# Tail of the transposed-product pipeline: the `turned` buffer folded into `passing`, ScalarE high splits of even and odd groups interleaved, and the VectorE transposes moved ahead

A Trainium2 kernel in raw Bass, reviewed for correctness before it was run.

## The reference

~~~python
import numpy as np
import jax
import jax.numpy as jnp
def _softmax(x, axis=-1):
    return jax.nn.softmax(x, axis=axis)
def _gelu(x):
    return jax.nn.gelu(x, approximate=True)
def _silu(x):
    return jax.nn.silu(x)
def _sigmoid(x):
    return jax.nn.sigmoid(x)
def _layernorm(x, axis=-1, eps=1e-05):
    m = jnp.mean(x, axis=axis, keepdims=True)
    v = jnp.var(x, axis=axis, keepdims=True)
    return (x - m) / jnp.sqrt(v + eps)
def _scatter_add(tgt, idx, src, axis=0):
    return tgt.at[idx].add(src)
def _segment_sum(src, seg, n):
    return jax.ops.segment_sum(src, seg, n)
kernel_name = 'mk_adj_resnorm_d1_adj_r2_a5696c'
def setup_inputs(seed: int=0):
    np.random.seed(seed)
    _w = jnp.asarray
    def _rec_inputs():
        import jax
        import jax.numpy as jnp
        _gk = jax.random.key(seed)
        x = -0.0005207 + 1.001 * jax.random.normal(jax.random.fold_in(_gk, 1), (4096, 128), jnp.float32)
        _a = jax.random.bernoulli(jax.random.fold_in(_gk, 2), 0.000488281, (4096, 4096))
        _a = jnp.logical_or(_a, jnp.swapaxes(_a, -1, -2))
        _a = jnp.logical_or(_a, jnp.eye(4096, dtype=bool))
        _af = _a.astype(jnp.float32)
        _af = _af * jax.random.uniform(jax.random.fold_in(_gk, 3), (4096, 4096), jnp.float32, 0.05, 5.41998)
        adj = _af
        return (x, adj)
    x, adj = _rec_inputs()
    def _L0_gnn_setup():
        import jax, jax.numpy as jnp
        import numpy as np
        N = 4096
        C = 128
        key = jax.random.key(seed)
        k1, k2, k3 = jax.random.split(key, 3)
        x = jax.random.normal(k1, (N, C), dtype=jnp.float32)
        evals = jax.random.uniform(k2, (N,), dtype=jnp.float32)
        evecs = jax.random.normal(k3, (N, N), dtype=jnp.float32)
        t = jnp.ones((1,), dtype=jnp.float32)
        return {'x': x, 'evals': evals, 'evecs': evecs, 't': t}
    _L0_gnn_all = _L0_gnn_setup()
    _L0_gnn_in = {k: v for k, v in _L0_gnn_all.items() if k in ('evals', 't')}
    del _L0_gnn_all
    return {'x': x, 'adj': adj, 'L0_gnn_evals': _L0_gnn_in['evals'], 'L0_gnn_t': _L0_gnn_in['t']}
def reference(x, adj, L0_gnn_evals, L0_gnn_t):
    import jax
    import jax.numpy as jnp
    def _L0_gnn_ref(x, evals, evecs, t):
        import jax, jax.numpy as jnp
        import numpy as np
        N = 4096
        C = 128
        t_eff = jnp.clip(t[0], 1e-08, None)
        x_spec = jnp.einsum('nk,nc->kc', evecs, x)
        coefs = jnp.exp(-evals * t_eff)[:, None]
        out = jnp.einsum('nk,kc->nc', evecs, coefs * x_spec)
        return out
    x = _layernorm(x + _L0_gnn_ref(x, L0_gnn_evals, adj, L0_gnn_t), axis=-1)
    return x
_drawn_inputs = setup_inputs
def setup_inputs(seed=0):
    import zlib
    import numpy as np
    out = dict(_drawn_inputs(seed))
    spreads = {}
    factors = {}
    for name, (base, spread) in spreads.items():
        noise = np.random.default_rng([zlib.crc32(name.encode()), seed]).standard_normal(out[name].shape)
        drawn = base * np.exp(spread * noise) if base else spread * noise
        out[name] = jnp.asarray(drawn.astype(out[name].dtype))
    for name, factor in factors.items():
        out[name] = (out[name] * factor).astype(out[name].dtype)
    return out
~~~

## The kernel before

This version passed the check below.

~~~python
from contextlib import ExitStack
import concourse.bass as bass
from concourse import mybir
F32 = mybir.dt.float32
F32R = mybir.dt.float32r
ALU = mybir.AluOpType
ACT = mybir.ActivationFunctionType
P = 128
Q = 32
W = 512
U = W // P
BUFFERS = 4
KEPT = 8
PASSING = 2
TURN = 16
EPS = 1e-5
T_MIN = 1e-8
def heat_layernorm(nc: bass.Bass, x: bass.AP, adj: bass.AP, evals: bass.AP, t: bass.AP, out: bass.AP):
    N, C = x.shape
    G = N // W
    B = N // W
    GROUPS = B * G
    TILES = GROUPS * U
    LAG = G + 1
    KT = N // P
    TURNS = (GROUPS - LAG) // TURN
    TT = TURN * U
    LEAD = LAG * U
    TAIL = TILES - LEAD
    assert C == P and N % W == 0 and TURN == 2 * G == 2 * KEPT and B % 2 == 0 and LAG % 2 == 1
    def rows(a, g):
        if g % 2 == 0:
            return a.rearrange("(g p u) c -> g p u c", p=P, u=U)[g]
        return a.rearrange("(g u p) c -> g p u c", p=P, u=U)[g]
    adj_by_quadrant = adj.rearrange("(g m r) k -> g r m k", r=Q, m=W // Q)
    with ExitStack() as ctx:
        def sb(name, shape, dt=F32):
            return ctx.enter_context(nc.sbuf_tensor(name, shape, dt))
        def sem(name):
            return ctx.enter_context(nc.semaphore(name))
        kept = sb("kept", [P, KEPT, U, W])
        passing = sb("passing", [P, PASSING, U, W])
        again = sb("again", [P, PASSING, W // Q, P])
        turned = sb("turned", [P, U, W])
        x_hi = sb("x_hi", [P, G, U, C], F32R)
        x_lo = sb("x_lo", [P, G, U, C], F32R)
        acc = sb("acc", [P, G, W])
        a_hi = sb("a_hi", [P, BUFFERS, W], F32R)
        a_lo = sb("a_lo", [P, BUFFERS, W], F32R)
        at_hi = sb("at_hi", [P, BUFFERS, W], F32R)
        at_lo = sb("at_lo", [P, BUFFERS, W], F32R)
        y_sb = sb("y_sb", [P, 2, W])
        s_hi = sb("s_hi", [P, 2, 2, U, C], F32R)
        s_lo = sb("s_lo", [P, 2, 2, U, C], F32R)
        ident = sb("ident", [P, P])
        evals_sb = sb("evals_sb", [KT, 2, P])
        t_sb = sb("t_sb", [KT, 1])
        neg_t = sb("neg_t", [KT, 1])
        coef_rows = sb("coef_rows", [KT, 2, P])
        coef = sb("coef", [P, 2, KT])
        eps_sb = sb("eps_sb", [P, 1])
        stats = sb("stats", [P, U, 6])
        mean_var = sb("mean_var", [P, 2, U, 2])
        std = sb("std", [P, 2, U])
        rstd = sb("rstd", [P, 2, U])
        shift = sb("shift", [P, 2, U])
        y_ps = ctx.enter_context(nc.psum_tensor("y_ps", [P, 2, W], F32))
        o_ps = ctx.enter_context(nc.psum_tensor("o_ps", [P, 2, W], F32))
        at_ps = ctx.enter_context(nc.psum_tensor("at_ps", [P, U, W], F32))
        x_loaded = [sem(f"x_loaded{g}") for g in range(G)]
        kept_loaded = [sem(f"kept_loaded{k}") for k in range(KEPT)]
        passing_loaded = [sem(f"passing_loaded{k}") for k in range(PASSING)]
        again_loaded = [sem(f"again_loaded{k}") for k in range(PASSING)]
        spectrum_loaded = sem("spectrum_loaded")
        out_stored = sem("out_stored")
        ident_zeroed = sem("ident_zeroed")
        ident_ready = sem("ident_ready")
        t_ready = sem("t_ready")
        eps_ready = sem("eps_ready")
        coef_rows_ready = sem("coef_rows_ready")
        coef_transposed = sem("coef_transposed")
        coef_ready = sem("coef_ready")
        x_hi_ready = sem("x_hi_ready")
        x_lo_ready = sem("x_lo_ready")
        x_transposed = sem("x_transposed")
        a_hi_ready = sem("a_hi_ready")
        a_lo_ready_dve = sem("a_lo_ready_dve")
        a_lo_ready_pool = sem("a_lo_ready_pool")
        first_done = sem("first_done")
        at_transposed = sem("at_transposed")
        at_turned = sem("at_turned")
        at_hi_ready = sem("at_hi_ready")
        at_lo_ready_dve = sem("at_lo_ready_dve")
        at_lo_ready_pool = sem("at_lo_ready_pool")
        second_done = sem("second_done")
        acc_written = sem("acc_written")
        y_copied = sem("y_copied")
        y_transposed = sem("y_transposed")
        s_scaled = sem("s_scaled")
        s_hi_ready = sem("s_hi_ready")
        s_ready = sem("s_ready")
        rows_transposed = sem("rows_transposed")
        stats_ready = sem("stats_ready")
        mean_var_ready = sem("mean_var_ready")
        std_ready = sem("std_ready")
        rstd_ready = sem("rstd_ready")
        shift_ready = sem("shift_ready")
        rows_ready = sem("rows_ready")
        def adj_tile(n):
            i = n // U
            return kept[:, i // 2 % KEPT, n % U] if i % 2 == 0 else passing[:, i // 2 % PASSING, n % U]
        def own(m):
            return m // U // 2 * U + m % U + 1
        def odd(m):
            return m // U % 2 == 1
        def on_pool(m):
            return m >= TAIL and odd(m)
        def pool_count(m):
            return sum(on_pool(k) for k in range(TAIL, m + 1))
        def at_tile(m):
            return turned[:, m % U] if on_pool(m) else at_ps[:, m % U]
        def at_hi_tile(m):
            return (a_hi if m >= TAIL and (m - TAIL) // BUFFERS % 2 == 0 else at_hi)[:, m % BUFFERS]
        def at_lo_tile(m):
            return (a_lo if m >= TAIL and (m - TAIL) // BUFFERS % 2 == 0 else at_lo)[:, m % BUFFERS]
        def finished(i):
            return i - LAG - 1 - (GROUPS - G)
        def s_made(i):
            return [(i // G - 1, i % G)] if i % G < 2 and G <= i <= GROUPS + 1 else []
        out_rows = [kept[:, 0:2].rearrange("p k u w -> p (k u) w")[:, g] for g in range(G)]
        block = ctx.enter_context(nc.Block())
        @block.sync
        def _(sp):
            def load_kept(i, turn=0):
                sp.dma_start(kept[:, i // 2 % KEPT], rows(adj, i % G)[:, :, bass.ts(turn * 2 + i // G, W)]
                             ).then_inc(kept_loaded[i // 2 % KEPT], 16)
            def load_passing(i, turn=0):
                sp.dma_start(passing[:, i // 2 % PASSING], rows(adj, i % G)[:, :, bass.ts(turn * 2 + i // G, W)]
                             ).then_inc(passing_loaded[i // 2 % PASSING], 16)
            def load_again(j, turn=0):
                for b in range(U):
                    columns = bass.ds(turn * (2 * W) + (j // G * W + b * P), P)
                    sp.dma_start(again[b * Q:(b + 1) * Q, j // 2 % PASSING], adj_by_quadrant[j % G, :, :, columns]
                                 ).then_inc(again_loaded[j // 2 % PASSING], 16)
            def step(i, turn=0):
                j = i - LAG
                if i % 2 == 1:
                    if 0 <= j and i + 7 < GROUPS:
                        sp.wait_ge(at_transposed, turn * (TT // 2) + own(j * U + U - 1))
                        load_kept(i + 7, turn)
                    if i + 4 < GROUPS:
                        sp.wait_ge(first_done, turn * TT + (i + 1) * U)
                        load_passing(i + 4, turn)
                elif 0 <= j and j + 4 < GROUPS:
                    sp.wait_ge(at_turned, turn * (TT // 2) + own(j * U + U - 1))
                    load_again(j + 4, turn)
            for i in range(LAG + 6):
                if i < G:
                    sp.dma_start(acc[:, i].rearrange("p (u c) -> p u c", u=U), rows(x, i)).then_inc(x_loaded[i], 16)
                if i % 2 == 0:
                    load_kept(i)
                elif i < 4:
                    load_passing(i)
                elif i <= LAG + 2:
                    step(i - 4)
                if i == LAG + 1:
                    load_again(1)
                if i == LAG + 3:
                    load_again(3)
            with sp.Fori(0, TURNS) as turn:
                for i in range(LAG, LAG + TURN):
                    step(i, turn)
            for i in range(LAG + TURNS * TURN, GROUPS + LAG):
                step(i)
            for g in range(G):
                sp.wait_ge(rows_ready, U * (g + 1))
                sp.dma_start(rows(out, g), out_rows[g].rearrange("p (u c) -> p u c", u=U)).then_inc(out_stored, 16)
            sp.wait_ge(out_stored, 16 * G)
        @block.gpsimd
        def _(pool):
            pool.memset(ident[:], 0.0).then_inc(ident_zeroed, 1)
            pool.wait_ge(ident_zeroed, 1)
            pool.affine_select(out=ident[:], in_=ident[:], compare_op=ALU.not_equal, fill=1.0, base=0,
                               pattern=[[-1, P]], channel_multiplier=1).then_inc(ident_ready, 1)
            pool.dma_start(evals_sb[:, 0], evals.rearrange("(k p) -> k p", p=P)).then_inc(spectrum_loaded, 16)
            for b in range(B):
                pool.dma_start(evals_sb[b * U:(b + 1) * U, 1].rearrange("k (b c) -> k b c", c=Q),
                              evals[b * W:(b + 1) * W].rearrange("(b k c) -> k b c", k=U, c=Q)
                              ).then_inc(spectrum_loaded, 16)
            pool.dma_start(t_sb[:], t.rearrange("(a b) -> a b", a=1).to_broadcast([KT, 1])).then_inc(spectrum_loaded, 16)
            def split_low(n, turn=0):
                pool.wait_ge(a_hi_ready, turn * TT + (n + 1))
                pool.tensor_tensor(a_lo[:, n % BUFFERS], adj_tile(n), a_hi[:, n % BUFFERS].bitcast(F32),
                                   ALU.subtract).then_inc(a_lo_ready_pool, 1)
            with pool.Fori(0, TURNS) as turn:
                for n in range(LEAD, LEAD + TT):
                    split_low(n, turn)
            for n in range(LEAD + TURNS * TT, TILES):
                split_low(n)
            for m in range(TAIL, TILES):
                if on_pool(m):
                    pool.wait_ge(at_hi_ready, m + 1)
                    pool.tensor_tensor(at_lo_tile(m), turned[:, m % U], at_hi_tile(m).bitcast(F32),
                                       ALU.subtract).then_inc(at_lo_ready_pool, 1)
        @block.scalar
        def _(act):
            def split_high(n, turn=0):
                i = n // U
                if n % U == 0 and i % 2 == 0:
                    act.wait_ge(kept_loaded[i // 2 % KEPT], turn * 16 + 16 * (i // 2 // KEPT + 1))
                if n % U == 0 and i % 2 == 1:
                    act.wait_ge(passing_loaded[i // 2 % PASSING],
                                turn * (16 * TURN // 2 // PASSING) + 16 * (i // 2 // PASSING + 1))
                if n >= BUFFERS:
                    act.wait_ge(first_done, turn * TT + (n + 1 - BUFFERS))
                act.activation(a_hi[:, n % BUFFERS], adj_tile(n), ACT.Copy).then_inc(a_hi_ready, 1)
            def split_high_transposed(m, turn=0):
                if odd(m):
                    act.wait_ge(at_turned, turn * (TT // 2) + own(m))
                    act.wait_ge(second_done, turn * TT + (m + 1 - (2 * BUFFERS if m >= TAIL else BUFFERS)))
                else:
                    act.wait_ge(at_transposed, turn * (TT // 2) + own(m))
                if TAIL <= m < TAIL + BUFFERS:
                    act.wait_ge(first_done, m + 1 - TAIL + TILES - BUFFERS)
                act.activation(at_hi_tile(m), at_tile(m), ACT.Copy).then_inc(at_hi_ready, 1)
            def copy_y(b, turn=0):
                act.wait_ge(first_done, turn * TT + G * U * (b + 1))
                if b >= 1:
                    act.wait_ge(s_ready, turn * 4 + 2 * b)
                act.activation(y_sb[:, 0], y_ps[:, b % 2], ACT.Copy).then_inc(y_copied, 1)
                act.activation(y_sb[:, 1].rearrange("p (k b c) -> p k b c", k=U, c=Q),
                               y_ps[:, b % 2].rearrange("p (b k c) -> p k b c", k=U, c=Q), ACT.Copy).then_inc(y_copied, 1)
            def split_s_high(b, order, turn=0):
                act.wait_ge(s_scaled, turn * 4 + (2 * b + order + 1))
                if b >= 2:
                    act.wait_ge(second_done, turn * TT + G * U * (b - 1))
                act.activation(s_hi[:, b % 2, order], y_sb[:, order].rearrange("p (u c) -> p u c", u=U), ACT.Copy).then_inc(s_hi_ready, 1)
            def deviation(g):
                act.wait_ge(mean_var_ready, g + 1)
                if g >= 2:
                    act.wait_ge(rstd_ready, g - 1)
                act.activation(std[:, g % 2], mean_var[:, g % 2, :, 1], ACT.Sqrt, bias=eps_sb[:]).then_inc(std_ready, 1)
            def normalise(g, u):
                act.wait_ge(shift_ready, g + 1)
                act.activation(out_rows[g][:, u * C:(u + 1) * C], y_ps[:, g % 2, u * C:(u + 1) * C], ACT.Identity,
                               scale=rstd[:, g % 2, u:u + 1], bias=shift[:, g % 2, u:u + 1]).then_inc(rows_ready, 1)
            def step(i, turn=0):
                j = i - LAG
                for u in range(U):
                    if i < GROUPS:
                        split_high(i * U + u, turn)
                    for b, order in s_made(i):
                        if order == 0 and u == 2:
                            copy_y(b, turn)
                    if j >= 0:
                        split_high_transposed(j * U + u, turn)
                    for b, order in s_made(i - 1):
                        if u == 1:
                            split_s_high(b, order, turn)
                    if u == 1 and finished(i) >= 1:
                        deviation(finished(i) - 1)
                    if u == 3 and finished(i) >= 1:
                        normalise(finished(i) - 1, 0)
                    if u < 3 and finished(i) >= 2:
                        normalise(finished(i) - 2, u + 1)
            for g in range(G):
                act.wait_ge(x_loaded[g], 16)
                act.activation(x_hi[:, g], acc[:, g].rearrange("p (u c) -> p u c", u=U), ACT.Copy).then_inc(x_hi_ready, 1)
                step(g)
                act.wait_ge(x_transposed, g + 1)
                act.wait_ge(x_lo_ready, g + 1)
                act.activation(acc[:, g], at_ps[:, g % U], ACT.Copy).then_inc(acc_written, 1)
            act.wait_ge(spectrum_loaded, 16 * (B + 2))
            act.wait_ge(t_ready, 1)
            act.activation(coef_rows[:], evals_sb[:], ACT.Exp, scale=neg_t[:]).then_inc(coef_rows_ready, 1)
            step(G)
            with act.Fori(0, TURNS) as turn:
                for i in range(LAG, LAG + TURN):
                    step(i, turn)
            act.wait_ge(eps_ready, 1)
            for i in range(LAG + TURNS * TURN, GROUPS + LAG):
                step(i)
            for u in range(1, U):
                normalise(G - 3, u)
            for g in (G - 2, G - 1):
                deviation(g)
                for u in range(U):
                    normalise(g, u)
        @block.vector
        def _(dve):
            dve.memset(eps_sb[:], EPS).then_inc(eps_ready, 1)
            def split_low(n):
                dve.wait_ge(a_hi_ready, n + 1)
                dve.tensor_tensor(a_lo[:, n % BUFFERS], adj_tile(n), a_hi[:, n % BUFFERS].bitcast(F32),
                                  ALU.subtract).then_inc(a_lo_ready_dve, 1)
            def turn_tile(m, turn=0):
                j = m // U
                if m % U == 0:
                    dve.wait_ge(again_loaded[j // 2 % PASSING],
                                turn * (16 * U * TURN // 2 // PASSING) + 16 * U * (j // 2 // PASSING + 1))
                if not on_pool(m):
                    dve.wait_ge(at_lo_ready_dve, turn * TT + (m - U + 1 - pool_count(m - U)))
                k = m % U
                dve.transpose(at_tile(m).rearrange("p (m r) -> p m r", r=Q),
                              again[:, j // 2 % PASSING, :, k * Q:(k + 1) * Q]).then_inc(at_turned, 1)
            def split_low_transposed(m, turn=0):
                dve.wait_ge(at_hi_ready, turn * TT + (m + 1))
                dve.tensor_tensor(at_lo_tile(m), at_tile(m),
                                  at_hi_tile(m).bitcast(F32), ALU.subtract).then_inc(at_lo_ready_dve, 1)
            def accumulate(j, turn=0):
                dve.wait_ge(second_done, turn * TT + U * (j + 1))
                dve.tensor_tensor(acc[:, j % G], o_ps[:, j % 2], acc[:, j % G], ALU.add).then_inc(acc_written, 1)
            def scale_s(b, order, turn=0):
                dve.wait_ge(y_transposed, turn * 4 + (2 * b + order + 1))
                c = coef[:, order, bass.ds(turn * (2 * U) + b * U, U)].unsqueeze(2).to_broadcast([P, U, C])
                dve.tensor_tensor(y_sb[:, order].rearrange("p (u c) -> p u c", u=U),
                                  y_ps[:, b % 2].rearrange("p (u c) -> p u c", u=U), c, ALU.mult).then_inc(s_scaled, 1)
            def split_s_low(b, order, turn=0):
                dve.wait_ge(s_hi_ready, turn * 4 + (2 * b + order + 1))
                dve.tensor_tensor(s_lo[:, b % 2, order], y_sb[:, order].rearrange("p (u c) -> p u c", u=U),
                                  s_hi[:, b % 2, order].bitcast(F32), ALU.subtract).then_inc(s_ready, 1)
            def statistics(g):
                dve.wait_ge(rows_transposed, g + 1)
                for u in range(U):
                    dve.bn_stats(stats[:, u], y_ps[:, g % 2, u * C:(u + 1) * C]).then_inc(stats_ready, 1)
                dve.wait_ge(stats_ready, U * (g + 1))
                if g >= 2:
                    dve.wait_ge(std_ready, g - 1)
                for u in range(U):
                    last = dve.bn_aggr(mean_var[:, g % 2, u], stats[:, u])
                last.then_inc(mean_var_ready, 1)
            def shift_and_scale(g):
                dve.wait_ge(std_ready, g + 1)
                if g >= 2:
                    dve.wait_ge(rows_ready, U * (g - 1))
                dve.reciprocal(rstd[:, g % 2], std[:, g % 2]).then_inc(rstd_ready, 1)
                dve.wait_ge(rstd_ready, g + 1)
                dve.scalar_tensor_tensor(shift[:, g % 2], mean_var[:, g % 2, :, 0], -1.0, rstd[:, g % 2],
                                         ALU.mult, ALU.mult).then_inc(shift_ready, 1)
            def tile_step(i, u, turn=0):
                j = i - LAG
                m = j * U + u
                for b, order in s_made(i):
                    if u == 3:
                        scale_s(b, order, turn)
                for b, order in s_made(i - 1):
                    if u == 0:
                        split_s_low(b, order, turn)
                if u == 0 and finished(i) >= 1:
                    shift_and_scale(finished(i) - 1)
                if u == 3 and finished(i) >= 0:
                    statistics(finished(i))
                if j >= 0 and m + 2 < TILES and not on_pool(m + 2):
                    split_low_transposed(m + 2, turn)
                if j >= 0 and m + 4 < TILES and odd(m + 4):
                    turn_tile(m + 4, turn)
            def step(i, turn=0):
                for u in range(1, U):
                    tile_step(i, u, turn)
                tile_step(i + 1, 0, turn)
                if i >= LAG:
                    accumulate(i - LAG, turn)
            for g in range(G):
                dve.wait_ge(x_hi_ready, g + 1)
                dve.tensor_tensor(x_lo[:, g], acc[:, g].rearrange("p (u c) -> p u c", u=U),
                                  x_hi[:, g].bitcast(F32), ALU.subtract).then_inc(x_lo_ready, 1)
                for n in range(g * U, (g + 1) * U):
                    split_low(n)
            dve.wait_ge(spectrum_loaded, 16 * (B + 2))
            dve.tensor_scalar(neg_t[:], t_sb[:], T_MIN, -1.0, ALU.max, ALU.mult).then_inc(t_ready, 1)
            for n in range(G * U, LEAD):
                split_low(n)
            dve.wait_ge(coef_transposed, 1)
            dve.tensor_copy(coef[:].rearrange("p o k -> p (o k)"), o_ps[:, 0, 0:2 * KT]).then_inc(coef_ready, 1)
            dve.wait_ge(coef_ready, 1)
            for u in range(U):
                tile_step(G, u)
            split_low_transposed(0)
            split_low_transposed(1)
            tile_step(LAG, 0)
            with dve.Fori(0, TURNS) as turn:
                for i in range(LAG, LAG + TURN):
                    step(i, turn)
            for i in range(LAG + TURNS * TURN, GROUPS + LAG):
                step(i)
            statistics(G - 1)
            shift_and_scale(G - 1)
        @block.tensor
        def _(pe):
            pe.wait_ge(ident_ready, 1)
            def transpose_tiles(m):
                for u in range(U):
                    last = pe.transpose(at_ps[:, m % U, u * P:(u + 1) * P],
                                        kept[:, m // U // 2 % KEPT, u, m % U * P:(m % U + 1) * P], ident[:])
                last.then_inc(at_transposed, 1)
            def first_product(n, turn=0):
                i, y = n // U, y_ps[:, n // U // G % 2]
                g, u = i % G, n % U
                first, end = g == 0 and u == 0, g == G - 1 and u == U - 1
                hi, lo = a_hi[:, n % BUFFERS], a_lo[:, n % BUFFERS]
                pe.wait_ge(a_hi_ready, turn * TT + (n + 1))
                if first and i // G >= 2:
                    pe.wait_ge(s_scaled, turn * 4 + 2 * (i // G - 1))
                pe.matmul(y, x_hi[:, g, u], hi, start=first, stop=False)
                pe.matmul(y, x_lo[:, g, u], hi, start=False, stop=False)
                if n < LEAD:
                    pe.wait_ge(a_lo_ready_dve, n + 1)
                else:
                    pe.wait_ge(a_lo_ready_pool, turn * TT + (n + 1 - LEAD))
                pe.matmul(y, x_hi[:, g, u], lo, start=False, stop=end).then_inc(first_done, 1)
            def second_product(m, turn=0):
                j, k, o = m // U, m % U, o_ps[:, m // U % 2]
                s_h, s_l = s_hi[:, j // G % 2, j % 2, k], s_lo[:, j // G % 2, j % 2, k]
                hi, lo = at_hi_tile(m), at_lo_tile(m)
                if k == 0:
                    if j % G < 2:
                        pe.wait_ge(s_ready, turn * 4 + (2 * (j // G) + j % G + 1))
                    pe.wait_ge(acc_written, turn * TURN + (G + j - 1))
                pe.wait_ge(at_hi_ready, turn * TT + (m + 1))
                pe.matmul(o, s_h, hi, start=k == 0, stop=False)
                pe.matmul(o, s_l, hi, start=False, stop=False)
                if on_pool(m):
                    pe.wait_ge(at_lo_ready_pool, pool_count(m))
                elif m >= TAIL:
                    pe.wait_ge(at_lo_ready_dve, m + 1 - pool_count(m))
                else:
                    pe.wait_ge(at_lo_ready_dve, turn * TT + (m + 1))
                pe.matmul(o, s_h, lo, start=False, stop=k == U - 1).then_inc(second_done, 1)
            def transpose_y(b, order, turn=0):
                pe.wait_ge(y_copied, turn * 4 + 2 * (b + 1))
                if order == 1:
                    pe.wait_ge(s_scaled, turn * 4 + (2 * b + 1))
                for k in range(U):
                    last = pe.transpose(y_ps[:, b % 2, k * C:(k + 1) * C], y_sb[:, order, k * P:(k + 1) * P], ident[:])
                last.then_inc(y_transposed, 1)
            def transpose_rows(g):
                pe.wait_ge(acc_written, GROUPS + g + 1)
                if g >= 2:
                    pe.wait_ge(rows_ready, U * (g - 1))
                for u in range(U):
                    last = pe.transpose(y_ps[:, g % 2, u * C:(u + 1) * C], acc[:, g, u * P:(u + 1) * P], ident[:])
                last.then_inc(rows_transposed, 1)
            def step(i, turn=0):
                j = i - LAG
                for u in range(U):
                    m = j * U + u
                    if j >= 0 and m + 3 < TILES and not odd(m + 3):
                        transpose_tiles(m + 3)
                    if i < GROUPS:
                        first_product(i * U + u, turn)
                    for b, order in s_made(i):
                        if u == 1:
                            transpose_y(b, order, turn)
                    if j >= 0:
                        second_product(m, turn)
                    if u == 1 and finished(i) >= 0:
                        transpose_rows(finished(i))
            for g in range(G):
                pe.wait_ge(x_loaded[g], 16)
                if g >= U:
                    pe.wait_ge(acc_written, g - U + 1)
                for u in range(U):
                    last = pe.transpose(at_ps[:, g % U, u * P:(u + 1) * P], acc[:, g, u * C:(u + 1) * C], ident[:])
                last.then_inc(x_transposed, 1)
                pe.wait_ge(x_lo_ready, g + 1)
                step(g)
            pe.wait_ge(coef_rows_ready, 1)
            for order in range(2):
                last = pe.transpose(o_ps[:, 0, order * KT:(order + 1) * KT], coef_rows[:, order],
                                    ident[0:KT, 0:KT])
            last.then_inc(coef_transposed, 1)
            step(G)
            pe.wait_ge(acc_written, G)
            for m in range(3):
                transpose_tiles(m)
            with pe.Fori(0, TURNS) as turn:
                for i in range(LAG, LAG + TURN):
                    step(i, turn)
            for i in range(LAG + TURNS * TURN, GROUPS + LAG):
                step(i)
            transpose_rows(G - 1)
def kernel(x, adj, L0_gnn_evals, L0_gnn_t):
    import numpy as np
    from concourse import bacc
    from concourse.bass_utils import run_bass_kernel_spmd
    nc = bacc.Bacc("TRN2", target_bir_lowering=False, num_devices=1)
    given = {"x": x, "adj": adj, "evals": L0_gnn_evals, "t": L0_gnn_t}
    arrays = {name: np.ascontiguousarray(a) for name, a in given.items()}
    ins = [nc.dram_tensor(name, a.shape, mybir.dt.from_np(a.dtype), kind="ExternalInput").ap()
           for name, a in arrays.items()]
    out = nc.dram_tensor("out", arrays["x"].shape, F32, kind="ExternalOutput").ap()
    heat_layernorm(nc, *ins, out)
    return run_bass_kernel_spmd(nc, [arrays], core_ids=[0]).results[0]["out"]
~~~

## The change

The separate `turned` buffer is dropped. In the tail, after the first product no longer needs the `passing` slots, VectorE's 32-row transposes for the Pool path land in `passing` instead, which saves SBUF. ScalarE now rounds the tail's even and odd tiles in alternation, so that the slower Pool subtraction of an odd group starts one group earlier. `hi_count` translates a tile number into its place in the new order, and odd tiles of the tail are turned five tiles ahead instead of four so that they are ready sooner.

~~~diff
--- before.py
+++ after.py
@@ -40,9 +40,8 @@
             return ctx.enter_context(nc.semaphore(name))
         kept = sb("kept", [P, KEPT, U, W])
         passing = sb("passing", [P, PASSING, U, W])
         again = sb("again", [P, PASSING, W // Q, P])
-        turned = sb("turned", [P, U, W])
         x_hi = sb("x_hi", [P, G, U, C], F32R)
         x_lo = sb("x_lo", [P, G, U, C], F32R)
         acc = sb("acc", [P, G, W])
         a_hi = sb("a_hi", [P, BUFFERS, W], F32R)
@@ -108,18 +107,28 @@
         rows_ready = sem("rows_ready")
         def adj_tile(n):
             i = n // U
             return kept[:, i // 2 % KEPT, n % U] if i % 2 == 0 else passing[:, i // 2 % PASSING, n % U]
+        def hi_order(j):
+            if j * U <= TAIL:
+                return [[j * U + u] for u in range(U)]
+            return [[j * U + u, (j + 1) * U + u] if j % 2 == 0 else [] for u in range(U)]
+        def hi_count(m):
+            if m < TAIL + U:
+                return m + 1
+            return m // (2 * U) * (2 * U) + 2 * (m % U) + 1 + odd(m)
         def own(m):
             return m // U // 2 * U + m % U + 1
         def odd(m):
             return m // U % 2 == 1
         def on_pool(m):
             return m >= TAIL and odd(m)
         def pool_count(m):
             return sum(on_pool(k) for k in range(TAIL, m + 1))
+        def turned_tile(m):
+            return passing[:, (m // U // 2 + 1) % PASSING, m % U]
         def at_tile(m):
-            return turned[:, m % U] if on_pool(m) else at_ps[:, m % U]
+            return turned_tile(m) if on_pool(m) else at_ps[:, m % U]
         def at_hi_tile(m):
             return (a_hi if m >= TAIL and (m - TAIL) // BUFFERS % 2 == 0 else at_hi)[:, m % BUFFERS]
         def at_lo_tile(m):
             return (a_lo if m >= TAIL and (m - TAIL) // BUFFERS % 2 == 0 else at_lo)[:, m % BUFFERS]
@@ -198,10 +207,10 @@
             for n in range(LEAD + TURNS * TT, TILES):
                 split_low(n)
             for m in range(TAIL, TILES):
                 if on_pool(m):
-                    pool.wait_ge(at_hi_ready, m + 1)
-                    pool.tensor_tensor(at_lo_tile(m), turned[:, m % U], at_hi_tile(m).bitcast(F32),
+                    pool.wait_ge(at_hi_ready, hi_count(m))
+                    pool.tensor_tensor(at_lo_tile(m), turned_tile(m), at_hi_tile(m).bitcast(F32),
                                        ALU.subtract).then_inc(at_lo_ready_pool, 1)
         @block.scalar
         def _(act):
             def split_high(n, turn=0):
@@ -252,9 +261,10 @@
                     for b, order in s_made(i):
                         if order == 0 and u == 2:
                             copy_y(b, turn)
                     if j >= 0:
-                        split_high_transposed(j * U + u, turn)
+                        for m in hi_order(j)[u]:
+                            split_high_transposed(m, turn)
                     for b, order in s_made(i - 1):
                         if u == 1:
                             split_s_high(b, order, turn)
                     if u == 1 and finished(i) >= 1:
@@ -298,14 +308,18 @@
                 if m % U == 0:
                     dve.wait_ge(again_loaded[j // 2 % PASSING],
                                 turn * (16 * U * TURN // 2 // PASSING) + 16 * U * (j // 2 // PASSING + 1))
                 if not on_pool(m):
-                    dve.wait_ge(at_lo_ready_dve, turn * TT + (m - U + 1 - pool_count(m - U)))
+                    dve.wait_ge(at_lo_ready_dve, turn * TT + (m - U + 1))
+                elif m < TAIL + 4 * U:
+                    dve.wait_ge(first_done, TILES - (2 * U if m < TAIL + 2 * U else 0))
+                else:
+                    dve.wait_ge(at_lo_ready_pool, pool_count(m - 4 * U))
                 k = m % U
                 dve.transpose(at_tile(m).rearrange("p (m r) -> p m r", r=Q),
                               again[:, j // 2 % PASSING, :, k * Q:(k + 1) * Q]).then_inc(at_turned, 1)
             def split_low_transposed(m, turn=0):
-                dve.wait_ge(at_hi_ready, turn * TT + (m + 1))
+                dve.wait_ge(at_hi_ready, turn * TT + hi_count(m))
                 dve.tensor_tensor(at_lo_tile(m), at_tile(m),
                                   at_hi_tile(m).bitcast(F32), ALU.subtract).then_inc(at_lo_ready_dve, 1)
             def accumulate(j, turn=0):
                 dve.wait_ge(second_done, turn * TT + U * (j + 1))
@@ -351,10 +365,11 @@
                 if u == 3 and finished(i) >= 0:
                     statistics(finished(i))
                 if j >= 0 and m + 2 < TILES and not on_pool(m + 2):
                     split_low_transposed(m + 2, turn)
-                if j >= 0 and m + 4 < TILES and odd(m + 4):
-                    turn_tile(m + 4, turn)
+                ahead = 4 if m + 4 < TAIL + U else 5
+                if j >= 0 and m + ahead < TILES and odd(m + ahead):
+                    turn_tile(m + ahead, turn)
             def step(i, turn=0):
                 for u in range(1, U):
                     tile_step(i, u, turn)
                 tile_step(i + 1, 0, turn)
@@ -415,9 +430,9 @@
                 if k == 0:
                     if j % G < 2:
                         pe.wait_ge(s_ready, turn * 4 + (2 * (j // G) + j % G + 1))
                     pe.wait_ge(acc_written, turn * TURN + (G + j - 1))
-                pe.wait_ge(at_hi_ready, turn * TT + (m + 1))
+                pe.wait_ge(at_hi_ready, turn * TT + hi_count(m))
                 pe.matmul(o, s_h, hi, start=k == 0, stop=False)
                 pe.matmul(o, s_l, hi, start=False, stop=False)
                 if on_pool(m):
                     pe.wait_ge(at_lo_ready_pool, pool_count(m))
~~~

## The check

The check is the build for the chip, then a run in the instruction-level simulator with its race detector on. The run must end, and the outputs must be finite and agree with the reference within bounds. The ways it can end:

A. it passes
B. a data race: two accesses to the same memory (SBUF, PSUM or DRAM) that nothing orders, a PSUM bank conflict among them
C. a semaphore race: a wait that different increments can meet, or an increment or clear that is not ordered with a wait and can change what the wait sees
D. deadlock or hang: instructions wait on each other for ever, whether the build finds the cycle, the simulator stops, or the run times out
E. NaN or inf turns up in an output or on the way
F. wrong values: finite, but they differ from the reference by more than the check allows
G. a read of memory that was never written or still holds another tile's data, or an access out of bounds
H. the build refuses the kernel: no space, an operand or instruction that the hardware rules do not allow, or a check of the builder such as low-precision accumulation
I. the chip stops the program with an error

## The review, before the run

Constants: U=4, G=8, GROUPS=64, TILES=256, LAG=9, LEAD=36, TAIL=220 (group j=55). The `Fori` loops cover j=0..47. The changed behaviour is all in the unrolled part, j≥55.

**Reuse of `passing`.** `turned_tile` gives slot 0 to j=55, slot 1 to 57, slot 0 to 59, slot 1 to 61 and slot 0 to 63.
- Slot 0 last held group 61 and slot 1 held group 63. `TILES - (2 * U if m < TAIL + 2 * U else 0)` gives `first_done` ≥ 248 for j=55 and ≥ 256 for j=57, which are the right ends. `first_done` implies the Pool and ScalarE reads, because PE waits on `a_lo_ready_pool`.
- Later reuse waits for `pool_count(m - 4 * U)`. Pool itself waited for ScalarE's read of the tile. Safe.
- The last `load_passing` is group 63, and ScalarE has waited for it. No DMA is left in flight.

**`at_ps`.** Dropping `pool_count(m - U)` for non-Pool turns changes nothing: only odd groups are turned, so m<220 there and the count was 0. PE's writes follow `second_product(m-4)` in program order. Safe.

**`a_hi`/`at_hi` reuse in the tail.** Odd groups use `a_hi`, guarded for group 55 by `first_done` ≥ m + 1 - TAIL + TILES - BUFFERS and from group 57 on by `second_done` ≥ m-7. Even groups use `at_hi`, guarded through `at_transposed` and PE order. Safe.

**`hi_count` against `hi_order`.** Positions 1..224 are m=0..223. Group 56 then gives 224, 228, 225, 229, 226, 230, 227, 231 at positions 225..232. `hi_count` yields 225 for m=224, 226 for 228, 227 for 225 and 228 for 229. The arithmetic is consistent.

**Coverage of turns.** Targets up to 223 come from m≤219 with `ahead` 4. Targets 228..231 come from m=223..226 with `ahead` 5. None is skipped or doubled.

**Order of waits between VectorE and ScalarE: the least trusted place.** A VectorE tile step runs `split_low_transposed(m + 2, turn)` first and `turn_tile(m + ahead, turn)` after it. Take `tile_step(64, 3)`, m=223:
1. `scale_s(7, 0)` can proceed: `copy_y(7)` precedes hi(222) on ScalarE, and PE transposes y in its step 64.
2. `split_low_transposed(225)` waits for `at_hi_ready` ≥ `hi_count(225)` = 224 + 2 + 1 = 227.
3. Only then does `turn_tile(228)` run, since 223 + 5 = 228.

ScalarE in step 65 runs hi(224), which is increment 225, then hi(228), then hi(225), which is increment 227. For hi(228), `act.wait_ge(at_turned, turn * (TT // 2) + own(m))` needs own(228) = 28·4 + 0 + 1 = 113. Odd groups 1..55 supply 28·4 = 112. Increment 113 is `turn_tile(228)`, which stands behind VectorE's wait for 227.

VectorE therefore holds at `at_hi_ready` ≥ 227 with 225 reached, and ScalarE holds at `at_turned` ≥ 113 with 112 reached. Each engine's stream is in order, so neither wait can be passed. No other engine increments either semaphore.

The rest then stops. PE waits at `second_product(224)` for `s_ready` ≥ 15, which is `split_s_low(7, 0)` in VectorE's next tile step. Pool waits at m=228 for `at_hi_ready` ≥ 226. Sync waits for `rows_ready`.

In the old order, hi(225) came directly after hi(224) and did not depend on tile 228, so a lookahead of four was enough. With the interleaved order, 228 has to be turned before the wait of `split_low_transposed(225)`. A lookahead of five misses that by one position within a tile step. The same pattern would recur at m=231 (233 against 236) and later.

**Numerics and build.** The splits and products are unchanged, the VectorE transpose writes fp32 SBUF of the same shape, and SBUF use falls. Nothing ahead of m=223 gives a race or a bad read.

Chances: A 4, B 3, C 1, D 89, E 0, F 1, G 1, H 1, I 0.

Forecast: D.

## The result

The version deadlocked.

~~~text
DeadlockException: Deadlock detected!
simulate(): machine quiescent with 18 timeline(s) still parked — deadlock:
  core 0 I-1691: parked on SemWait { wait: SyncWait { sync_type: semaphore, id: 137, ant_name: Some("at_turned"), wait_mode: sem_ge_imm, wait_value: Some(113), wait_reg: None }, receive_overhead_ns: 4 }
  core 0 I-2512: parked on SemWait { wait: SyncWait { sync_type: semaphore, id: 138, ant_name: Some("at_hi_ready"), wait_mode: sem_ge_imm, wait_value: Some(227), wait_reg: None }, receive_overhead_ns: 7 }
  core 0 I-2514: parked on DeviceAcquire { device: Engine { engine: DVE, component: WAIT_STAGE }, role: OTHER, parts: DeviceParts { mask: 65535, mode: 0 } }
  core 0 I-430: parked on SemWait { wait: SyncWait { sync_type: semaphore, id: 137, ant_name: Some("at_turned"), wait_mode: sem_ge_imm, wait_value: Some(116), wait_reg: None }, receive_overhead_ns: 0 }
  core 0 I-4439: parked on SemWait { wait: SyncWait { sync_type: semaphore, id: 147, ant_name: Some("s_ready"), wait_mode: sem_ge_imm, wait_value: Some(15), wait_reg: None }, receive_overhead_ns: 12 }
  core 0 I-803: parked on SemWait { wait: SyncWait { sync_type: semaphore, id: 138, ant_name: Some("at_hi_ready"), wait_mode: sem_ge_imm, wait_value: Some(226), wait_reg: None }, receive_overhead_ns: 35 }
  core 0 I-805: parked on DeviceAcquire { device: Engine { engine: Pool, component: WAIT_STAGE }, role: OTHER, parts: DeviceParts { mask: 65535, mode: 0 } }
  core 0 I-807: parked on DeviceAcquire { device: Engine { engine: Pool, component: WAIT_STAGE }, role: OTHER, parts: DeviceParts { mask: 65535, mode: 0 } }
  core 0 I-809: parked on DeviceAcquire { device: Engine { engine: Pool, component: WAIT_STAGE }, role: OTHER, parts: DeviceParts { mask: 65535, mode: 0 } }
  core 0 I-811: parked on DeviceAcquire { device: Engine { engine: Pool, component: WAIT_STAGE }, role: OTHER, parts: DeviceParts { mask: 65535, mode: 0 } }
  core 0 I-813: parked on DeviceAcquire { device: Engine { engine: Pool, component: WAIT_STAGE }, role: OTHER, parts: DeviceParts { mask: 65535, mode: 0 } }
  core 0 I-815: parked on DeviceAcquire { device: Engine { engine: Pool, component: WAIT_STAGE }, role: OTHER, parts: DeviceParts { mask: 65535, mode: 0 } }
  core 0 I-817: parked on DeviceAcquire { device: Engine { engine: Pool, component: WAIT_STAGE }, role: OTHER, parts: DeviceParts { mask: 65535, mode: 0 } }
  core 0 I-819: parked on DeviceAcquire { device: Engine { engine: Pool, component: WAIT_STAGE }, role: OTHER, parts: DeviceParts { mask: 65535, mode: 0 } }
[cut]
~~~

## The repair

A later version passed the same check. Against the failing version:

~~~diff
--- before.py
+++ after.py
@@ -366,7 +366,7 @@
                     statistics(finished(i))
                 if j >= 0 and m + 2 < TILES and not on_pool(m + 2):
                     split_low_transposed(m + 2, turn)
-                ahead = 4 if m + 4 < TAIL + U else 5
+                ahead = 4 if m + 4 < TAIL + U else 7
                 if j >= 0 and m + ahead < TILES and odd(m + ahead):
                     turn_tile(m + ahead, turn)
             def step(i, turn=0):
~~~

## Why

The deadlock joins two lines of the change. One is the interleaved ScalarE order in `hi_order`. The other is `ahead = 4 if m + 4 < TAIL + U else 5`, which sits below `split_low_transposed(m + 2, turn)` in `tile_step`.

**ScalarE's order.** For group 56, `hi_order` gives 224, 228, 225, 229, 226, 230, 227, 231. Tiles 0 to 223 account for 224 increments of `at_hi_ready`. So 224 makes it 225, 228 makes it 226 and 225 makes it 227.

Tile 228 is odd. Before its activation, ScalarE runs `act.wait_ge(at_turned, turn * (TT // 2) + own(m))`, with `own(228)` = 28·4 + 0 + 1 = 113. The odd groups 1 to 55 supply 28·4 = 112, so the missing increment is `turn_tile(228)`. In ScalarE's code this wait stands before the activation of 225.

**VectorE's order.** In `tile_step(64, 3)`, j is 55 and m is 223. The step calls `split_low_transposed(225)` first. That waits for `hi_count(225)` = 224 + 2 + 1 = 227. The call `turn_tile(228)`, from 223 + 5, comes after it in the same step.

**The cycle.** VectorE's wait for 227 stands before its `turn_tile(228)`, and ScalarE's wait for 113 stands before its activation of 225. VectorE waits for that activation, and ScalarE waits for that turn. Only ScalarE increments `at_hi_ready` and only VectorE increments `at_turned`, so nothing else can free either one.

**The message.** It shows one wait for `at_turned` to reach 113 and one for `at_hi_ready` to reach 227. The other parked waits follow from these two:
- `at_hi_ready` 226 is Pool's `hi_count(228)`.
- `s_ready` 15 is PE at `second_product(224)`. The increment it needs is VectorE's `split_s_low(7, 0)` in `tile_step(65, 0)`, behind the stuck wait.
- `at_turned` 116 is Sync in `step(66)`: j = 57, `load_again(61)`, and `own(231)` = 28·4 + 3 + 1.

**The repair.** It changes only the 5 to a 7. `turn_tile(228)` now runs at m = 221, two tile steps before `split_low_transposed(225)`. No wait is weakened or removed; this cycle is gone because the turn now stands before that wait.

In general, from group 56 on, splitting even-group tile k with k % U ≥ 1 happens at m = k − 2 and needs tile k + 3 already turned. The turn comes at m = k + 3 − ahead, after the split of that step. It must fall in an earlier step, so `ahead` must be at least 6. Seven leaves one step to spare. The 6 is only a lower bound from this one order; no version with 6 is shown to have run.

The turn of 228 now meets its wait for `first_done` ≥ 256 two steps earlier. PE's last first product is in its `step(63)`, which does not depend on `tile_step(64, 1)`, so this closes no new cycle.

**Not involved.** The removal of `turned`, the `turned_tile` slots in `passing`, the `first_done` and `at_lo_ready_pool` guards, the dropped `pool_count(m - U)` term and the formula in `hi_count` all stay as they were in the version that passed.

**Not settled.** The log is cut and prints awaited values, not reached ones, so 112 and 225 come from counting the code.

## On a chip

The kernel would very likely hang on a chip too: the waits are ordinary semaphore waits in the instruction streams of two engines, and each required increment lies behind the other engine's wait. The Trainium skill's "Debugging Trainium Hangs" lists an unsatisfiable set of semaphore waits as a cause of hangs; no chip run is shown.

## The review in hindsight

The review was right, and the deciding step was writing out one VectorE tile step in code order: "`split_low_transposed(225)` waits for `at_hi_ready` ≥ `hi_count(225)` = 224 + 2 + 1 = 227", then "Only then does `turn_tile(228)` run". Set beside ScalarE's order 224, 228, 225, this gave 113 and 227, two of the values the tool printed. It had first found `hi_count` consistent with `hi_order`, and it did not stop there: consistent counts do not show that the waits can be met.

One real flaw is the line "Sync waits for `rows_ready`". The tool shows a wait on `at_turned` for 116. The code gives it: in `step(66)`, j is 57 and `sp.wait_ge(at_turned, turn * (TT // 2) + own(j * U + U - 1))` needs own(231) = 116 before `load_again(61)`. Sync never reaches its stores. The forecast did not depend on this.

## What to carry to other kernels

When one engine's order of work is permuted, converting every wait value to the new position is not the whole check. For each wait, list what the producer must do before that position, and find where the waiting engine itself supplies any of it. If that supply stands after the wait in the waiter's own code, even later in the same step, the two engines hang. Derive a lower bound for a lookahead from this order, counting the order of calls inside one step, and still check cycles through other engines and the reuse of slots.
